# A change to a kernel

A Trainium2 kernel in raw Bass. Each change is traced through the code before it is run; then its result is given, and at the end why.

## The inputs

From the reference program:

~~~python
kernel_name = 'mk_xattn_ffn_d1_seqx_r2_7a18c0'
~~~

The reference program's inputs, by name, type and shape:

~~~text
x: float32 [16, 512, 512]
ctx_1024: float32 [16, 77, 512]
mask_Bx1xSxS2_ik0: int32 [16, 1, 512, 77]
L0_xattn_w_q: float32 [512, 512]
L0_xattn_b_q: float32 [512]
L0_xattn_w_k: float32 [512, 512]
L0_xattn_b_k: float32 [512]
L0_xattn_w_v: float32 [512, 512]
L0_xattn_b_v: float32 [512]
L0_xattn_w_out: float32 [512, 512]
L0_xattn_b_out: float32 [512]
L0_ffn_ln_gamma: float32 [512]
L0_ffn_ln_beta: float32 [512]
L0_ffn_fc1_q: int32 [512, 2048]
L0_ffn_fc1_scales: float32 [4, 2048]
L0_ffn_fc1_bias: float32 [2048]
L0_ffn_fc2_q: int32 [2048, 512]
L0_ffn_fc2_scales: float32 [16, 512]
L0_ffn_fc2_bias: float32 [512]
~~~

## The kernel

This version passes the check below. Parts that the changes do not touch are left out, as marked.

~~~python
from contextlib import ExitStack
import concourse.bass as bass
from concourse import mybir
F32 = mybir.dt.float32
F32R = mybir.dt.float32r
I32 = mybir.dt.int32
ALU = mybir.AluOpType
ACT = mybir.ActivationFunctionType
AX = mybir.AxisListType
P = 128
HI, LO = 0, 1
PASSES = ((HI, HI), (HI, LO), (LO, HI))
BATCH, SEQ, DM = 16, 512, 512
KEYS = 77
HEADS, DK = 16, 32
FF = 2048
EPS = 1e-5
ZERO_POINT = 128.0
SCALE = float(DK) ** -0.5
MASKED = -1.0e30
TT = SEQ // P
KT = DM // P
HG = P // DK
GK = HG * KEYS
NF = FF // P
CUTS = (0, 103, 206, GK)
CTX = BATCH * KEYS
# ... lines 28 to 34 stand in the diff
        for j in range(HG):
            a, b = max(CUTS[t], j * KEYS), min(CUTS[t + 1], (j + 1) * KEYS)
            if a < b:
                out.append((t, a - CUTS[t], a - j * KEYS, b - a, j))
    return out
def wait(eng, sem, value):
    if isinstance(value, int) and value <= 0:
        return
    eng.wait_ge(sem, value)
def by_parity(b, par):
    return b - par if par else b
def one(ap, b):
    return ap[b:b + 1] if isinstance(b, int) else ap[bass.ds(b, 1)]
def keys_and_values(nc, outer, ctxT, wT, b_k, b_v, k_dram, v_dram, w_q, w_o, k_diag, v_diag):
# ... lines 49 to 51 left out
    with ExitStack() as ctx:
        def sb(name, shape, dt=F32):
            return ctx.enter_context(nc.sbuf_tensor(name, shape, dt))
        def sem(name):
            return ctx.enter_context(nc.semaphore(name))
        raw = [sb(f"w_raw{i}", [P, KT, DM]) for i in range(2)]
        ctx_raw = [sb(f"ctx_raw{i}", [P, KT, CHUNK]) for i in range(2)]
        w_k = sb("w_k", [P, 2, KT, DM], F32R)
        w_v = sb("w_v", [P, 2, KT, DM], F32R)
        ctx_s = sb("ctx_split", [P, 2, KT, CTX], F32R)
        bk = sb("bk_col", [P, KT])
        bv = sb("bv_row", [P, DM])
        k_out = [sb(f"k_out{i}", [P, 2, CHUNK], F32R) for i in range(2)]
        v32 = [sb(f"v32_{i}", [P, DM]) for i in range(2)]
        v_out = [sb(f"v_out{i}", [P, 2, DM], F32R) for i in range(2)]
        bank = [ctx.enter_context(nc.psum_tensor(f"kv_bank{i}", [P, 512], F32)) for i in range(4)]
        split_to = [w_k, w_v, w_q, w_o]
        factor = [1.0, 1.0, SCALE, 1.0]
        w_in = [sem(f"w_in{i}") for i in range(4)]
        c_in = [sem(f"ctx_in{i}") for i in range(NC)]
        bias_in = sem("kv_bias_in")
        w_hi, w_lo = sem("kv_w_hi"), sem("kv_w_lo")
        c_hi, c_lo = sem("ctx_hi"), sem("ctx_lo")
        full = sem("kv_full")
        k_hi, k_lo = sem("k_hi"), sem("k_lo")
        v_sum, v_hi, v_lo = sem("v_sum"), sem("v_hi"), sem("v_lo")
        k_kept = [sem(f"k_kept{i}") for i in range(2)]
        v_kept = [sem(f"v_kept{i}") for i in range(2)]
        block = ctx.enter_context(nc.Block())
        NK = NC * KT
        @block.sync
        def _(sp):
            def load_w(i):
                sp.dma_start(raw[i % 2][:, :, :], wT[i].rearrange("(k p) n -> p k n", p=P)).then_inc(w_in[i], 16)
# ... lines 86 to 92 left out
            sp.dma_start(bv[:, :], b_v.partition_broadcast(P)).then_inc(bias_in, 16)
# ... lines 94 to 122 left out
        def _(act):
            def hi_w(i):
                act.wait_ge(w_in[i], 16)
                nc.scalar.activation(split_to[i][:, HI, :, :], raw[i % 2][:, :, :], ACT.Copy,
                                     scale=factor[i]).then_inc(w_hi, 1)
            def hi_ctx(c):
                act.wait_ge(c_in[c], 16)
                nc.scalar.activation(ctx_s[:, HI, :, c * CHUNK:(c + 1) * CHUNK], ctx_raw[c % 2][:, :, :],
                                     ACT.Copy).then_inc(c_hi, 1)
# ... lines 132 to 138 left out
            for n in range(NK):
# ... lines 140 to 143 left out
                nc.scalar.activation(k_out[n % 2][:, HI, :], bank[n % 4][:, 0:CHUNK], ACT.Identity,
                                     bias=bk[:, g:g + 1]).then_inc(k_hi, 1)
                if n in (4, 8):
                    hi_w(1 + n // 4)
            for r, (row, rows) in enumerate(ROWS):
# ... lines 149 to 151 left out
                nc.scalar.activation(v_out[r % 2][0:rows, HI, :], v32[r % 2][0:rows, :], ACT.Copy).then_inc(v_hi, 1)
        @block.vector
        def _(dve):
            def lo_w(i):
                dve.wait_ge(w_hi, i + 1)
                nc.vector.scalar_tensor_tensor(
                    out=split_to[i][:, LO, :, :], in0=raw[i % 2][:, :, :], scalar=factor[i],
                    in1=split_to[i][:, HI, :, :].bitcast(F32), op0=ALU.mult, op1=ALU.subtract).then_inc(w_lo, 1)
            def lo_ctx(c):
                dve.wait_ge(c_hi, c + 1)
                cols = slice(c * CHUNK, (c + 1) * CHUNK)
                nc.vector.tensor_tensor(ctx_s[:, LO, :, cols], ctx_raw[c % 2][:, :, :],
                                        ctx_s[:, HI, :, cols].bitcast(F32), ALU.subtract).then_inc(c_lo, 1)
# ... lines 165 to 170 left out
            for n in range(NK):
                g = n % KT
                dve.wait_ge(k_hi, n + 1)
                nc.vector.scalar_tensor_tensor(
                    out=k_out[n % 2][:, LO, :], in0=bank[n % 4][:, 0:CHUNK], scalar=bk[:, g:g + 1],
                    in1=k_out[n % 2][:, HI, :].bitcast(F32), op0=ALU.add, op1=ALU.subtract).then_inc(k_lo, 1)
                if n in (4, 8):
                    lo_w(1 + n // 4)
            def lo_v(r):
                rows = ROWS[r][1]
                dve.wait_ge(v_hi, r + 1)
                nc.vector.tensor_tensor(v_out[r % 2][0:rows, LO, :], v32[r % 2][0:rows, :],
                                        v_out[r % 2][0:rows, HI, :].bitcast(F32), ALU.subtract).then_inc(v_lo, 1)
            for r, (row, rows) in enumerate(ROWS):
                dve.wait_ge(full, NK + r + 1)
                wait(dve, v_lo, r - 1)
                nc.vector.tensor_tensor(v32[r % 2][0:rows, :], bank[(NK + r) % 4][0:rows, :], bv[0:rows, :],
                                        ALU.add).then_inc(v_sum, 1)
# ... lines 189 to 192 left out
        def _(pe):
            for n in range(NK):
# ... lines 195 to 201 left out
                for i, (s, m) in enumerate(PASSES):
                    for k in range(KT):
                        mm = nc.tensor.matmul(bank[n % 4][:, 0:CHUNK], w_k[:, s, k, g * P:(g + 1) * P],
                                              ctx_s[:, m, k, c * CHUNK:(c + 1) * CHUNK],
                                              start=(i == 0 and k == 0), stop=(i == 2 and k == KT - 1))
                mm.then_inc(full, 1)
            pe.wait_ge(w_lo, 2)
            for r, (row, rows) in enumerate(ROWS):
# ... lines 210 to 213 left out
                for i, (s, m) in enumerate(PASSES):
                    for k in range(KT):
                        mm = nc.tensor.matmul(bank[(NK + r) % 4][0:rows, :], ctx_s[:, s, k, row:row + rows],
# ... lines 217 to 241 left out
def attention(nc, x, mask, b_q, b_o, ident_dram, k_dram, v_dram, x2_dram, w_q, w_o, k_diag, v_diag):
    with ExitStack() as ctx:
        def sb(name, shape, dt=F32):
            return ctx.enter_context(nc.sbuf_tensor(name, shape, dt))
        def sem(name):
            return ctx.enter_context(nc.semaphore(name))
        ident = sb("ident", [P, P])
# ... lines 249 to 270 left out
        bias = sb("bias", [P, 2, TT, KEYS])
        score = ctx.enter_context(nc.psum_tensor("score", [P, TT, 512], F32))
        work = [ctx.enter_context(nc.psum_tensor(f"work{i}", [P, 512], F32)) for i in range(2)]
        tbank = [ctx.enter_context(nc.psum_tensor(f"tbank{i}", [P, 512], F32)) for i in range(2)]
        const_in = sem("const_in")
# ... lines 276 to 279 left out
        half_set, ln_own, var_done, rstd_done, ln_done, xn_done = (
            sem(n) for n in ("half_set", "ln_own", "var_done", "rstd_done", "ln_done", "xn_done"))
# ... lines 282 to 284 left out
        x_hi, q_hi, a_hi = sem("x_hi"), sem("q_hi"), sem("a_hi")
# ... lines 286 to 288 left out
        def run(eng, start, body, end):
            start()
            body(0, 0)
            body(1, 1)
            with eng.Fori(1, BATCH // 2 - 1) as pair:
                body(pair * 2, 0)
                body(pair * 2 + 1, 1)
            body(BATCH - 2, 0)
            body(LAST, 1)
            end()
        def exists(b):
            return not isinstance(b, int) or 0 <= b < BATCH
# ... lines 301 to 365 left out
            def end():
                store_x2(LAST - 1, 3)
                for t in range(TT):
                    load_res(LAST, t)
                for t in range(TT):
                    store_x2(LAST, t)
                for t in range(TT):
                    sp.wait_ge(x2_out[t], 16 * BATCH)
# ... lines 374 to 376 left out
            def finish_ln(b):
                if exists(b):
                    pool.wait_ge(var_done, b * 2 + 2)
                    wait(pool, xn_done, b * TT)
                    nc.gpsimd.tensor_tensor(rstd[:, :], var_eps[:, :], minus_half[:, :], ALU.pow).then_inc(rstd_done, 1)
                    pool.wait_ge(rstd_done, b + 1)
                    nc.gpsimd.tensor_tensor(shift[:, :], neg_mean[:, :], rstd[:, :], ALU.mult).then_inc(ln_done, 1)
# ... lines 384 to 410 left out
            def end():
                for t in range(TT):
                    add_bo(LAST, t)
# ... lines 414 to 455 left out
            def a_his(b, par, g):
                if exists(b):
                    act.wait_ge(work_full, ordinal(f"V{g}", b) + 1)
                    if g == 0 and exists(b - 2):
                        act.wait_ge(work_full, ordinal("O3", b - 2) + 1)
                    nc.scalar.activation(aT[:, par, HI, g, :], work[bank_of(f"V{g}", b)][:, :],
                                         ACT.Copy).then_inc(a_hi, 1)
# ... lines 463 to 498 left out
            def end():
                a_his(LAST, 1, 3)
            run(act, start, body, end)
        @block.vector
        def _(dve):
            def token_stats(b, tiles):
                if exists(b):
                    if tiles[0] == 0:
                        dve.wait_ge(x_in, b * 16 + 16)
                        wait(dve, ln_done, b)
                    for t in tiles:
                        nc.vector.bn_stats(stats[:, t, :], x_sb[:, t, :]).then_inc(ln_own, 1)
# ... lines 511 to 540 left out
            def a_los(b, par, g):
                if exists(b):
                    dve.wait_ge(a_hi, b * KT + (g + 1))
                    nc.vector.tensor_tensor(aT[:, par, LO, g, :], work[bank_of(f"V{g}", b)][:, :],
                                            aT[:, par, HI, g, :].bitcast(F32), ALU.subtract).then_inc(work_free, 1)
# ... lines 546 to 602 left out
            def body(b, par):
# ... lines 604 to 637 left out
            def end():
                project(LAST - 1, 3)
                a_los(LAST, 1, 3)
                for t in range(TT):
                    project(LAST, t)
            run(dve, start, body, end)
        @block.tensor
        def _(pe):
            def free_bank(what, b):
                wait(pe, work_free, ordinal(what, b) - 1)
                return work[bank_of(what, b)]
            def free_tile_bank(what, b):
                wait(pe, t_lo, ordinal(what, b) - 1)
                return tbank[bank_of(what, b)]
            def transpose_x(b, k):
                if exists(b):
                    if k == 0:
                        pe.wait_ge(xn_done, b * TT + TT)
                    to = free_tile_bank(f"A{k}", b)
                    for t in range(TT):
                        mm = nc.tensor.transpose(to[:, t * P:(t + 1) * P], x_sb[:, t, k * P:(k + 1) * P],
                                                 ident[:, :])
                    mm.then_inc(t_full, 1)
            def queries(b, g):
                if exists(b):
                    to = free_bank(f"Q{g}", b)
                    if g == 0:
                        pe.wait_ge(t_lo, ordinal("A3", b) + 1)
                    for i, (s, m) in enumerate(PASSES):
                        for k in range(KT):
                            mm = nc.tensor.matmul(to[:, :], w_q[:, s, k, g * P:(g + 1) * P], xT[:, m, k, :],
                                                  start=(i == 0 and k == 0), stop=(i == 2 and k == KT - 1))
                    mm.then_inc(work_full, 1)
            def scores(b, par, g):
                if exists(b):
                    pe.wait_ge(work_free, ordinal(f"Q{g}", b) + 1)
                    if g == 0:
                        pe.wait_ge(k_in[par], by_parity(b, par) * (8 * HG) + 16 * HG)
                    wait(pe, masked, b * KT + g)
                    for t in range(TT):
                        for i, (s, m) in enumerate(PASSES):
                            mm = nc.tensor.matmul(score[:, t, 0:GK], qT[:, g % 2, s, t * P:(t + 1) * P],
                                                  k_diag[:, par, m * KT + g, :], start=(i == 0), stop=(i == 2))
                    mm.then_inc(score_full, 1)
            def transpose_p(b, g, t):
                if t == 0:
                    pe.wait_ge(normed, b * KT + (g + 1))
                to = free_tile_bank(f"T{g}{t}", b)
                for tt in range(TT):
                    mm = nc.tensor.transpose(to[0:CUTS[t + 1] - CUTS[t], tt * P:(tt + 1) * P],
                                             prob[:, g, tt, CUTS[t]:CUTS[t + 1]], ident[:, :])
                mm.then_inc(t_full, 1)
            def weigh_values(b, par, g):
                if exists(b):
                    to = free_bank(f"V{g}", b)
                    pe.wait_ge(t_lo, ordinal(f"T{g}2", b) + 1)
                    if g == 0:
                        pe.wait_ge(v_in[par], (by_parity(b, par) + 2) * (8 * len(value_pieces())))
                    for t in range(3):
                        n = CUTS[t + 1] - CUTS[t]
                        for i, (s, m) in enumerate(PASSES):
                            mm = nc.tensor.matmul(to[:, :], v_diag[0:n, par, t, s * KT + g, :],
                                                  pT[0:n, g % 2, m, t, :],
                                                  start=(t == 0 and i == 0), stop=(t == 2 and i == 2))
                    mm.then_inc(work_full, 1)
            def project(b, par, t):
                if exists(b):
                    to = free_bank(f"O{t}", b)
                    if t == 0:
                        pe.wait_ge(work_free, ordinal("V3", b) + 1)
                    for i, (s, m) in enumerate(PASSES):
                        for g in range(KT):
                            mm = nc.tensor.matmul(to[:, :], aT[:, par, s, g, t * P:(t + 1) * P], w_o[:, m, g, :],
                                                  start=(i == 0 and g == 0), stop=(i == 2 and g == KT - 1))
                    mm.then_inc(work_full, 1)
            def start():
                pe.wait_ge(const_in, 48)
# ... lines 715 to 725 left out
            def body(b, par):
# ... lines 727 to 746 left out
                        weigh_values(b, par, g - 1)
            def end():
                project(LAST - 1, 0, 3)
                weigh_values(LAST, 1, 3)
                for t in range(TT):
                    project(LAST, 1, t)
            run(pe, start, body, end)
def feed_forward(nc, x2_dram, out, ident_dram, gamma, beta, q1, s1, b1, q2, s2, b2):
    with ExitStack() as ctx:
        def sb(name, shape, dt=F32):
# ... lines 757 to 779 stand in the diff
        carrier = sb("carrier3", [P, 2])
        h_scale, h_shift = rstds[:, 1, :], sb("h_shift", [P, TT])
        u_scale, u_shift = sb("u_scale", [P, TT]), sb("u_shift", [P, TT])
        y = sb("y", [P, 2, SEQ])
# ... lines 784 to 809 stand in the diff
            body(1, 1)
            with eng.Fori(1, BATCH // 2 - 1) as pair:
                body(pair * 2, 0)
                body(pair * 2 + 1, 1)
            body(BATCH - 2, 0)
            body(LAST, 1)
            end()
        def exists(b):
# ... lines 818 to 829 stand in the diff
                if exists(b):
                    if exists(b - 2):
                        sp.wait_ge(out_kept[par], by_parity(b, par) * (8 * TT))
                    sp.dma_start(x2[:, par, :, :], one(x2_dram, b).rearrange("o (t p) n -> (o p) t n", p=P)
                                 ).then_inc(x2_in[par], 16)
            def store(b, par):
                if exists(b):
                    for t in range(TT):
                        sp.wait_ge(out_ready, b * TT + (t + 1))
# ... lines 839 to 868 stand in the diff
                    store(b - 1, 1 - par)
                    load_x2(b + 1, 1 - par)
            def end():
                store(LAST, 1)
                for i in range(2):
                    sp.wait_ge(out_kept[i], 8 * TT * BATCH)
            run(sp, start, body, end)
        @block.gpsimd
        def _(pool):
            def residual(b, par):
                if exists(b):
                    for t in range(TT):
                        pool.wait_ge(r_done, b * TT + (t + 1))
                        nc.gpsimd.tensor_tensor(x2[:, par, t, :], x2[:, par, t, :], b2_half[:, :],
                                                ALU.add).then_inc(res_done, 1)
            def finish_ln(b):
                if exists(b):
                    pool.wait_ge(var_done, b * 3 + 3)
                    wait(pool, r_done, b * TT)
                    nc.gpsimd.tensor_tensor(rstds[:, :, :], var_eps[:, :, :], minus_half[:, :, :],
                                            ALU.pow).then_inc(rstd_done, 1)
                    pool.wait_ge(rstd_done, b + 1)
                    nc.gpsimd.tensor_tensor(h_shift[:, :], neg_mean[:, :], h_scale, ALU.mult).then_inc(ln_done, 1)
# ... lines 892 to 1001 stand in the diff
                        nc.vector.bn_aggr(mv[:, t, :], stats[:, t, :]).then_inc(own, 1)
                    mean, var = mv[:, :, 0], mv[:, :, 1]
                    dve.wait_ge(own, b * 8 + 8)
                    nc.vector.tensor_scalar(var_eps[:, 0, :], var, EPS, None, ALU.add).then_inc(var_done, 1)
# ... lines 1006 to 1081 stand in the diff
            def transpose_h(b, k):
# ... lines 1083 to 1119 stand in the diff
                    pe.wait_ge(w2_lo, f + 1)
                for t in range(TT):
                    if f == 0 and exists(b - 1):
                        pe.wait_ge(out_ready, b * TT + (t - 3))
                    for i, (s, m) in enumerate(PASSES):
                        mm = nc.tensor.matmul(acc[:, t, :], a[:, f % 2, s, t * P:(t + 1) * P], w2[:, m, f, :],
# ... lines 1126 to 1150 stand in the diff
              out):
    k_dram = nc.dram_tensor("k_kept_dram", (BATCH, P, 2, KT, KEYS), F32R, kind="Internal").ap()
    v_dram = nc.dram_tensor("v_kept_dram", (CTX, 2 * DM), F32R, kind="Internal").ap()
    x2_dram = nc.dram_tensor("x2_kept_dram", (BATCH, SEQ, DM), F32, kind="Internal").ap()
    with ExitStack() as ctx:
        w_q = ctx.enter_context(nc.sbuf_tensor("w_q", [P, 2, KT, DM], F32R))
        w_o = ctx.enter_context(nc.sbuf_tensor("w_o", [P, 2, KT, DM], F32R))
        k_diag = ctx.enter_context(nc.sbuf_tensor("k_diag", [P, 2, 2 * KT, GK], F32R))
        v_diag = ctx.enter_context(nc.sbuf_tensor("v_diag", [P, 2, 3, 2 * KT, P], F32R))
        keys_and_values(nc, ctx, ctxT, (wkT, wvT, wqT, woT), b_k, b_v, k_dram, v_dram, w_q, w_o, k_diag, v_diag)
        attention(nc, x, mask, b_q, b_o, ident, k_dram, v_dram, x2_dram, w_q, w_o, k_diag, v_diag)
    feed_forward(nc, x2_dram, out, ident, gamma, beta, q1, s1, b1, q2, s2, b2)
def kernel(x, ctx_1024, mask_Bx1xSxS2_ik0, L0_xattn_w_q, L0_xattn_b_q, L0_xattn_w_k, L0_xattn_b_k, L0_xattn_w_v,
           L0_xattn_b_v, L0_xattn_w_out, L0_xattn_b_out, L0_ffn_ln_gamma, L0_ffn_ln_beta, L0_ffn_fc1_q,
           L0_ffn_fc1_scales, L0_ffn_fc1_bias, L0_ffn_fc2_q, L0_ffn_fc2_scales, L0_ffn_fc2_bias):
    import numpy as np
    import concourse.bacc as bacc
    from concourse.bass_utils import run_bass_kernel_spmd
    def column(v):
        return np.asarray(v).reshape(-1, P).T
    arrays = {
        "x": x,
        "ctxT": np.asarray(ctx_1024).reshape(CTX, DM).T,
        "mask": np.asarray(mask_Bx1xSxS2_ik0).reshape(BATCH, SEQ, KEYS),
        "wqT": np.asarray(L0_xattn_w_q).T,
        "b_q": column(L0_xattn_b_q),
        "wkT": np.asarray(L0_xattn_w_k).T,
        "b_k": column(L0_xattn_b_k),
        "wvT": np.asarray(L0_xattn_w_v).T,
        "b_v": L0_xattn_b_v,
        "woT": np.asarray(L0_xattn_w_out).T,
        "b_o": L0_xattn_b_out,
        "identity": np.eye(P, dtype=np.float32),
# ... lines 1184 to 1190 stand in the diff
        "fc2_bias": L0_ffn_fc2_bias,
    }
    nc = bacc.Bacc("TRN2", target_bir_lowering=False, num_devices=1)
    given, args = {}, []
    for name, a in arrays.items():
        a = np.ascontiguousarray(a)
        given[f"in_{name}"] = a
        args.append(nc.dram_tensor(f"in_{name}", a.shape, mybir.dt.from_np(a.dtype), kind="ExternalInput").ap())
    out = nc.dram_tensor("out_x", (BATCH, SEQ, DM), F32, kind="ExternalOutput").ap()
    xattn_ffn(nc, *args, out)
    return run_bass_kernel_spmd(nc, [given], core_ids=[0]).results[0]["out_x"]
~~~

## The check

Each version is built for the chip and then run in the instruction-level simulator with its race detector on. The run must end, and the outputs must be finite and agree with the reference within bounds. A version can fail by a data race, a semaphore race, a deadlock, NaN or inf, wrong values, a read of memory that it has not written, or a refusal by the build. The simulator fills memory that was never written with NaN and refuses most reads of bytes that still belong to an earlier tile.

## Change 1, to the kernel above

~~~diff
--- before.py
+++ after.py
@@ -28,7 +28,7 @@
 CHUNK_B = 4
 CHUNK = CHUNK_B * KEYS
 LAST = BATCH - 1
-STAGED = 3
+LOADS = 4
 def value_pieces():
     out = []
     for t in range(3):
@@ -757,23 +757,22 @@
             return ctx.enter_context(nc.sbuf_tensor(name, shape, dt))
         def sem(name):
             return ctx.enter_context(nc.semaphore(name))
-        hT = [sb("hT0", [P, 2, KT, SEQ], F32R)]
-        stage_at = nc.sbuf_base
-        hT.append(sb("hT1", [P, 2, KT, SEQ], F32R))
-        h = sb("h", [P, TT, DM])
-        def staged(name, n, dt):
-            return [nc.alloc_sbuf_tensor_at(f"{name}{i}", [P, 512], dt, offset=stage_at + 2048 * (4 * i + n))
-                    for i in range(STAGED)]
-        q1_sb, q2_sb = staged("q1_sb", 0, I32), staged("q2_sb", 1, I32)
-        w1_f, w2_f = staged("w1_f", 2, F32), staged("w2_f", 3, F32)
-        w1 = sb("w1", [P, 2, KT, FF], F32R)
+        ident = sb("ident3", [P, P])
+        w1_at = nc.sbuf_base
+        w1 = sb("w1", [P, KT, FF], F32R)
+        w1_codes = nc.alloc_sbuf_tensor_at("w1_codes", [P, KT, FF], I32, offset=w1_at)
+        w2_at = nc.sbuf_base
         w2 = sb("w2", [P, 2, NF, DM], F32R)
-        ident = sb("ident3", [P, P])
+        w2_codes = nc.alloc_sbuf_tensor_at("w2_codes", [P, 2, NF, DM], I32, offset=w2_at)
+        w2_f = nc.alloc_sbuf_tensor_at("w2_f", [P, 2, NF, DM], F32, offset=w2_at)
+        hT = [sb(f"hT{i}", [P, 2, KT, SEQ], F32R) for i in range(2)]
         gam, bet = sb("gamma_col", [P, KT]), sb("beta_col", [P, KT])
-        b1_in = sb("b1_in", [P, NF])
-        b1_all, b1_half = sb("b1_all", [P, NF]), sb("b1_half", [P, NF])
+        s1_col = sb("s1_col", [P, KT, NF])
+        b1_col = sb("b1_col", [P, NF])
         b2_half = sb("b2_half", [P, DM])
         x2 = sb("x2", [P, 2, TT, DM])
+        h = sb("h", [P, TT, DM])
+        h_f = sb("h_f", [P, 2, SEQ])
         stats, mv = sb("stats3", [P, TT, 6]), sb("mv3", [P, TT, 2])
         var_eps, rstds = sb("var_eps3", [P, 2, TT]), sb("rstds", [P, 2, TT])
         neg_mean, minus_half = sb("neg_mean3", [P, TT]), sb("minus_half3", [P, 2, TT])
@@ -784,26 +783,26 @@
         th = sb("th", [P, 2, SEQ])
         a = sb("a", [P, 2, 2, SEQ], F32R)
         acc = ctx.enter_context(nc.psum_tensor("acc", [P, TT, 512], F32))
-        f_bank = [ctx.enter_context(nc.psum_tensor(f"f_bank{i}", [P, 512], F32)) for i in range(2)]
-        h_bank = [ctx.enter_context(nc.psum_tensor(f"h_bank{i}", [P, 512], F32)) for i in range(2)]
+        g_bank = [ctx.enter_context(nc.psum_tensor(f"g_bank{k}", [P, 512], F32)) for k in range(KT)]
         const_in, b2_done = sem("const_in3"), sem("b2_done")
-        w_in = [sem(f"w_in3_{i}") for i in range(STAGED)]
-        q_f, w_f, w1_hi, w1_lo, w2_hi, w2_lo = (sem(n) for n in ("q_f", "w_f", "w1_hi", "w1_lo", "w2_hi", "w2_lo"))
-        b1_full, b1_sum, b1_done = sem("b1_full"), sem("b1_sum"), sem("b1_done")
+        w_in = [sem(f"w_in3_{i}") for i in range(LOADS)]
+        w1_done, q_f, w_f, w2_hi, w2_lo = (sem(n) for n in ("w1_done", "q_f", "w_f", "w2_hi", "w2_lo"))
         x2_in = [sem(f"x2_in{i}") for i in range(2)]
         out_kept = [sem(f"out_kept{i}") for i in range(2)]
         half_set, own, var_done, rstd_done, ln_done = (
             sem(n) for n in ("half_set3", "ln_own3", "var_done3", "rstd_done3", "ln_done3"))
         h_done, r_done, res_done = sem("h_done"), sem("r_done"), sem("res_done")
-        h_full, h_hi, h_lo = sem("h_full"), sem("h_hi"), sem("h_lo")
-        f_full, th_done, y_done, a_done, a_hi, a_lo = (
-            sem(n) for n in ("f_full", "th_done", "y_done", "a_done", "a_hi3", "a_lo3"))
-        g_done, acc_full, out_ready = sem("g_done"), sem("acc_full"), sem("out_ready")
+        h_full, h_scaled, h_hi, h_lo = sem("h_full"), sem("h_scaled"), sem("h_hi"), sem("h_lo")
+        g_full, y_begun, added, th_done, a_done, a_hi, a_lo = (
+            sem(n) for n in ("g_full", "y_begun", "added", "th_done", "a_done", "a_hi3", "a_lo3"))
+        f2_done, acc_full, out_ready = sem("f2_done"), sem("acc_full"), sem("out_ready")
         block = ctx.enter_context(nc.Block())
         AHEAD = 2
-        IN_H = NF - 2
-        NEXT_LN = 3
-        NEXT_H = (6, 8, 10, 12)
+        ADDS = KT - 1
+        NEXT_STATS = {2: (0, 1), 3: (2, 3)}
+        NEXT_ROWS = {4: (0, 1), 5: (2, 3)}
+        NEXT_RES = {6: (0, 1), 7: (2, 3)}
+        NEXT_H = {8: 0, 9: 1, 11: 2, 13: 3}
         def run(eng, start, body, end):
             start()
             body(0, 0)
@@ -818,12 +817,8 @@
             return not isinstance(b, int) or 0 <= b < BATCH
         def first(b):
             return isinstance(b, int) and b == 0
-        def next_ln(b):
-            return NF - 4 if first(b) else NEXT_LN
-        def next_h(b, f):
-            if first(b):
-                return {NF - 2: (0, 1), NF - 1: (2, 3)}.get(f, ())
-            return (NEXT_H.index(f),) if f in NEXT_H else ()
+        def back(b, f, steps):
+            return (b, f - steps) if f >= steps else (b - 1, f - steps + NF)
         @block.sync
         def _(sp):
             def load_x2(b, par):
@@ -839,30 +834,24 @@
                         sp.dma_start(one(out, b)[:, t * P:(t + 1) * P, :].rearrange("o p n -> (o p) n"),
                                      x2[:, par, t, :]).then_inc(out_kept[par], 16)
             def load_w(f):
-                i = f % STAGED
-                if f >= STAGED:
-                    sp.wait_ge(w1_lo, f - STAGED + 1)
-                    sp.wait_ge(w2_lo, f - STAGED + 1)
-                    sp.wait_ge(b1_full, f - STAGED + 1)
-                elif f == STAGED - 1:
-                    sp.wait_ge(h_full, KT)
+                if f >= LOADS:
+                    sp.wait_ge(w2_lo, f - LOADS + 1)
                 cols = slice(f * P, (f + 1) * P)
-                sp.dma_start(q1_sb[i][:, :].rearrange("p (k n) -> p k n", n=P),
-                             q1.rearrange("(k p) n -> p k n", p=P)[:, :, cols]).then_inc(w_in[i], 16)
-                sp.dma_start(w1_f[i][:, :].rearrange("p (k n) -> p k n", n=P),
-                             s1[:, cols].partition_broadcast(P)).then_inc(w_in[i], 16)
-                sp.dma_start(q2_sb[i][:, :], q2[cols, :]).then_inc(w_in[i], 16)
-                sp.dma_start(w2_f[i][:, :], s2[f, :].partition_broadcast(P)).then_inc(w_in[i], 16)
+                sp.dma_start(w1_codes[:, :, cols], q1.rearrange("(k p) n -> p k n", p=P)[:, :, cols]
+                             ).then_inc(w_in[f % LOADS], 16)
+                sp.dma_start(w2_codes[:, LO, f, :], q2[cols, :]).then_inc(w_in[f % LOADS], 16)
+                sp.dma_start(w2_f[:, HI, f, :], s2[f, :].partition_broadcast(P)).then_inc(w_in[f % LOADS], 16)
             def start():
                 load_x2(0, 0)
                 load_w(0)
-                for to, of in ((ident, ident_dram), (gam, gamma), (bet, beta), (b1_in, b1)):
+                for to, of in ((ident, ident_dram), (gam, gamma), (bet, beta), (b1_col, b1)):
                     sp.dma_start(to[:, :], of).then_inc(const_in, 16)
+                sp.dma_start(s1_col[:, :, :], s1).then_inc(const_in, 16)
                 load_w(1)
                 sp.dma_start(b2_half[:, :], b2.partition_broadcast(P)).then_inc(const_in, 16)
                 load_w(2)
                 load_x2(1, 1)
-                for f in range(STAGED, NF):
+                for f in range(3, NF):
                     load_w(f)
             def body(b, par):
                 if not first(b):
@@ -892,110 +881,124 @@
                     nc.gpsimd.tensor_tensor(u_shift[:, :], neg_mean[:, :], rstds[:, 0, :], ALU.mult).then_inc(ln_done, 1)
                     nc.gpsimd.tensor_scalar(u_scale[:, :], rstds[:, 0, :], 1.0, None, ALU.add).then_inc(ln_done, 1)
             def dequantise(f):
-                i = f % STAGED
-                pool.wait_ge(w_in[i], 64 * (f // STAGED + 1))
-                for q in (q1_sb[i], q2_sb[i]):
-                    nc.gpsimd.tensor_scalar(q[:, :].bitcast(F32), q[:, :], -ZERO_POINT, None,
-                                            ALU.add).then_inc(q_f, 1)
-                for n, (q, w) in enumerate(((q1_sb[i], w1_f[i]), (q2_sb[i], w2_f[i]))):
-                    pool.wait_ge(q_f, 2 * f + n + 1)
-                    nc.gpsimd.tensor_tensor(w[:, :], q[:, :].bitcast(F32), w[:, :], ALU.mult).then_inc(w_f, 1)
+                cols = slice(f * P, (f + 1) * P)
+                pool.wait_ge(w_in[f % LOADS], 48 * (f // LOADS + 1))
+                nc.gpsimd.tensor_scalar(w1[:, :, cols], w1_codes[:, :, cols], -ZERO_POINT, None,
+                                        ALU.add).then_inc(w1_done, 1)
+                w = w2_f[:, LO, f, :]
+                nc.gpsimd.tensor_scalar(w, w2_codes[:, LO, f, :], -ZERO_POINT, None, ALU.add).then_inc(q_f, 1)
+                pool.wait_ge(q_f, f + 1)
+                nc.gpsimd.tensor_tensor(w, w, w2_f[:, HI, f, :], ALU.mult).then_inc(w_f, 1)
+            def h_los(b, par):
+                if exists(b):
+                    for k in range(KT):
+                        pool.wait_ge(h_hi, b * KT + (k + 1))
+                        nc.gpsimd.tensor_tensor(hT[par][:, LO, k, :], h_f[:, k % 2, :],
+                                                hT[par][:, HI, k, :].bitcast(F32), ALU.subtract).then_inc(h_lo, 1)
             def start():
                 nc.gpsimd.memset(minus_half[:, :, :], -0.5).then_inc(half_set, 1)
                 pool.wait_ge(half_set, 1)
                 finish_ln(0)
                 dequantise(0)
+                h_los(0, 0)
                 dequantise(1)
                 pool.wait_ge(b2_done, 1)
-                residual(0, 0)
             def body(b, par):
                 if first(b):
-                    for f in range(AHEAD, NF):
+                    for f in range(AHEAD, 2 * AHEAD):
                         dequantise(f)
-                finish_ln(b + 1)
+                    residual(0, 0)
+                    for f in range(2 * AHEAD, NF):
+                        dequantise(f)
+                        if f == 8:
+                            finish_ln(1)
+                else:
+                    finish_ln(b + 1)
                 residual(b + 1, 1 - par)
+                h_los(b + 1, 1 - par)
             run(pool, start, body, lambda: None)
         @block.scalar
         def _(act):
-            def make_h(b, par):
-                if exists(b):
-                    act.wait_ge(ln_done, b * 3 + 3)
-                    if exists(b - 1):
-                        act.wait_ge(h_full, b * KT)
-                    if isinstance(b, int) and b == 1:
-                        act.wait_ge(w1_lo, IN_H + 1)
-                        act.wait_ge(w2_lo, IN_H + 1)
-                        act.wait_ge(b1_full, IN_H + 1)
-                    for t in range(TT):
+            def make_h(b, par, tiles):
+                if exists(b):
+                    if tiles[0] == 0:
+                        act.wait_ge(ln_done, b * 3 + 3)
+                        if exists(b - 1):
+                            act.wait_ge(h_full, b * KT)
+                    for t in tiles:
                         nc.scalar.activation(h[:, t, :], x2[:, par, t, :], ACT.Identity,
                                              scale=rstds[:, 1, t:t + 1], bias=h_shift[:, t:t + 1]).then_inc(h_done, 1)
-            def make_r(b, par):
-                if exists(b):
-                    for t in range(TT):
+            def make_r(b, par, tiles):
+                if exists(b):
+                    for t in tiles:
                         act.wait_ge(h_done, b * TT + (t + 1))
                         nc.scalar.activation(x2[:, par, t, :], x2[:, par, t, :], ACT.Identity,
                                              scale=u_scale[:, t:t + 1], bias=u_shift[:, t:t + 1]).then_inc(r_done, 1)
             def h_his(b, par, k):
                 if exists(b):
                     act.wait_ge(h_full, b * KT + (k + 1))
-                    if isinstance(b, int) and b == 1:
-                        act.wait_ge(w1_lo, NF)
-                        act.wait_ge(w2_lo, NF)
-                        act.wait_ge(b1_full, NF)
-                    if exists(b - 2):
-                        act.wait_ge(f_full, (b - 1) * NF)
-                    nc.scalar.activation(hT[par][:, HI, k, :], h_bank[k % 2][:, :], ACT.Copy).then_inc(h_hi, 1)
+                    wait(act, h_lo, b * KT + (k - 1))
+                    nc.scalar.activation(h_f[:, k % 2, :], g_bank[k][:, :], ACT.Identity,
+                                         scale=gam[:, k:k + 1], bias=bet[:, k:k + 1]).then_inc(h_scaled, 1)
+                    act.wait_ge(h_scaled, b * KT + (k + 1))
+                    if k == 0 and exists(b - 2):
+                        act.wait_ge(g_full, (b - 1) * (NF * KT))
+                    nc.scalar.activation(hT[par][:, HI, k, :], h_f[:, k % 2, :], ACT.Copy).then_inc(h_hi, 1)
             def split_w(f):
-                act.wait_ge(w_f, 2 * f + 2)
-                for k in range(KT):
-                    nc.scalar.activation(w1[:, HI, k, f * P:(f + 1) * P], w1_f[f % STAGED][:, k * P:(k + 1) * P],
-                                         ACT.Copy, scale=gam[:, k:k + 1]).then_inc(w1_hi, 1)
-                nc.scalar.activation(w2[:, HI, f, :], w2_f[f % STAGED][:, :], ACT.Copy, scale=0.25).then_inc(w2_hi, 1)
-            def silu(b, f):
-                i = f % 2
+                act.wait_ge(w_f, f + 1)
+                nc.scalar.activation(w2[:, HI, f, :], w2_f[:, LO, f, :], ACT.Copy,
+                                     scale=0.25).then_inc(w2_hi, 1)
+            def begin(b, f):
                 n = b * NF + f
-                act.wait_ge(f_full, n + 1)
-                if first(b):
-                    act.wait_ge(b1_done, f + 1)
+                act.wait_ge(g_full, n * KT + 1)
                 wait(act, a_lo, n - 1)
-                nc.scalar.activation(th[:, i, :], f_bank[i][:, :], ACT.Tanh, scale=0.5,
-                                     bias=b1_half[:, f:f + 1]).then_inc(th_done, 1)
-                nc.scalar.activation(y[:, i, :], f_bank[i][:, :], ACT.Identity,
-                                     bias=b1_all[:, f:f + 1]).then_inc(y_done, 1)
+                nc.scalar.activation(y[:, f % 2, :], g_bank[0][:, :], ACT.Identity, scale=s1_col[:, 0, f:f + 1],
+                                     bias=b1_col[:, f:f + 1]).then_inc(y_begun, 1)
+            def tanh(b, f):
+                n = b * NF + f
+                act.wait_ge(added, (n + 1) * ADDS)
+                nc.scalar.activation(th[:, f % 2, :], y[:, f % 2, :], ACT.Tanh, scale=0.5).then_inc(th_done, 1)
             def a_his(b, f):
-                n = b * NF + f
-                act.wait_ge(a_done, n + 1)
-                wait(act, g_done, n - 1)
-                nc.scalar.activation(a[:, f % 2, HI, :], y[:, f % 2, :], ACT.Copy).then_inc(a_hi, 1)
+                if exists(b):
+                    n = b * NF + f
+                    act.wait_ge(a_done, n + 1)
+                    wait(act, f2_done, n - 1)
+                    nc.scalar.activation(a[:, f % 2, HI, :], y[:, f % 2, :], ACT.Copy).then_inc(a_hi, 1)
             def start():
-                act.wait_ge(const_in, 80)
-                make_h(0, 0)
+                act.wait_ge(const_in, 96)
+                make_h(0, 0, range(TT))
                 split_w(0)
                 for k in range(KT):
                     h_his(0, 0, k)
                 split_w(1)
-                make_r(0, 0)
+                make_r(0, 0, range(TT))
             def body(b, par):
                 for f in range(NF):
+                    if f - 1 in NEXT_H:
+                        h_his(b + 1, 1 - par, NEXT_H[f - 1])
+                    begin(b, f)
+                    a_his(*back(b, f, 1))
                     if first(b) and f + AHEAD < NF:
                         split_w(f + AHEAD)
-                    silu(b, f)
-                    a_his(b, f)
-                    if f == next_ln(b) + 1:
-                        make_h(b + 1, 1 - par)
-                    if f == next_ln(b) + 2:
-                        make_r(b + 1, 1 - par)
-                    for k in next_h(b, f):
-                        h_his(b + 1, 1 - par, k)
-            run(act, start, body, lambda: None)
+                    if f in NEXT_ROWS:
+                        make_h(b + 1, 1 - par, NEXT_ROWS[f])
+                    if f in NEXT_RES:
+                        make_r(b + 1, 1 - par, NEXT_RES[f])
+                    tanh(b, f)
+            def end():
+                a_his(LAST, NF - 1)
+            run(act, start, body, end)
         @block.vector
         def _(dve):
-            def layernorms(b, par):
-                if exists(b):
-                    dve.wait_ge(x2_in[par], by_parity(b, par) * 8 + 16)
-                    wait(dve, ln_done, b * 3)
-                    for t in range(TT):
+            def token_stats(b, par, tiles):
+                if exists(b):
+                    if tiles[0] == 0:
+                        dve.wait_ge(x2_in[par], by_parity(b, par) * 8 + 16)
+                        wait(dve, ln_done, b * 3)
+                    for t in tiles:
                         nc.vector.bn_stats(stats[:, t, :], x2[:, par, t, :]).then_inc(own, 1)
+            def layernorms(b):
+                if exists(b):
                     dve.wait_ge(own, b * 8 + 4)
                     nc.vector.tensor_copy(carrier[:, 1:2], carrier[:, 0:1])
                     for t in range(TT):
@@ -1006,76 +1009,69 @@
                     nc.vector.tensor_scalar(var_eps[:, 1, :], var, 1.0 + EPS, EPS * EPS,
                                             ALU.mult, ALU.add).then_inc(var_done, 1)
                     nc.vector.tensor_scalar(neg_mean[:, :], mean, -1.0, None, ALU.mult).then_inc(var_done, 1)
-            def h_los(b, par, k):
-                if exists(b):
-                    dve.wait_ge(h_hi, b * KT + (k + 1))
-                    nc.vector.tensor_tensor(hT[par][:, LO, k, :], h_bank[k % 2][:, :],
-                                            hT[par][:, HI, k, :].bitcast(F32), ALU.subtract).then_inc(h_lo, 1)
             def split_w(f):
-                i = f % STAGED
-                dve.wait_ge(w1_hi, KT * (f + 1))
-                for k in range(KT):
-                    ins = nc.vector.scalar_tensor_tensor(
-                        out=w1[:, LO, k, f * P:(f + 1) * P], in0=w1_f[i][:, k * P:(k + 1) * P],
-                        scalar=gam[:, k:k + 1], in1=w1[:, HI, k, f * P:(f + 1) * P].bitcast(F32),
-                        op0=ALU.mult, op1=ALU.subtract)
-                ins.then_inc(w1_lo, 1)
                 dve.wait_ge(w2_hi, f + 1)
-                nc.vector.scalar_tensor_tensor(out=w2[:, LO, f, :], in0=w2_f[i][:, :], scalar=0.25,
+                nc.vector.scalar_tensor_tensor(out=w2[:, LO, f, :], in0=w2_f[:, LO, f, :], scalar=0.25,
                                                in1=w2[:, HI, f, :].bitcast(F32),
                                                op0=ALU.mult, op1=ALU.subtract).then_inc(w2_lo, 1)
-            def finish_bias(f):
-                dve.wait_ge(b1_full, f + 1)
-                nc.vector.tensor_tensor(b1_all[:, f:f + 1], h_bank[f % 2][:, f:f + 1], b1_in[:, f:f + 1],
-                                        ALU.add).then_inc(b1_sum, 1)
-                dve.wait_ge(b1_sum, f + 1)
-                nc.vector.tensor_scalar(b1_half[:, f:f + 1], b1_all[:, f:f + 1], 0.5, None,
-                                        ALU.mult).then_inc(b1_done, 1)
+            def add_group(b, f, k):
+                n = b * NF + f
+                dve.wait_ge(g_full, n * KT + (k + 1))
+                if k == 1:
+                    dve.wait_ge(y_begun, n + 1)
+                else:
+                    dve.wait_ge(added, n * ADDS + (k - 1))
+                nc.vector.scalar_tensor_tensor(out=y[:, f % 2, :], in0=g_bank[k][:, :], scalar=s1_col[:, k, f:f + 1],
+                                               in1=y[:, f % 2, :], op0=ALU.mult, op1=ALU.add).then_inc(added, 1)
             def activate(b, f):
-                i, n = f % 2, b * NF + f
-                dve.wait_ge(th_done, n + 1)
-                dve.wait_ge(y_done, n + 1)
-                nc.vector.scalar_tensor_tensor(out=y[:, i, :], in0=th[:, i, :], scalar=1.0, in1=y[:, i, :],
-                                               op0=ALU.add, op1=ALU.mult).then_inc(a_done, 1)
-                dve.wait_ge(a_hi, n + 1)
-                nc.vector.tensor_tensor(a[:, i, LO, :], y[:, i, :], a[:, i, HI, :].bitcast(F32),
-                                        ALU.subtract).then_inc(a_lo, 1)
-            def outputs(b, par):
-                if exists(b):
-                    for t in range(TT):
+                if exists(b):
+                    dve.wait_ge(th_done, b * NF + (f + 1))
+                    nc.vector.scalar_tensor_tensor(out=y[:, f % 2, :], in0=th[:, f % 2, :], scalar=1.0,
+                                                   in1=y[:, f % 2, :], op0=ALU.add, op1=ALU.mult).then_inc(a_done, 1)
+            def a_los(b, f):
+                if exists(b):
+                    dve.wait_ge(a_hi, b * NF + (f + 1))
+                    nc.vector.tensor_tensor(a[:, f % 2, LO, :], y[:, f % 2, :], a[:, f % 2, HI, :].bitcast(F32),
+                                            ALU.subtract).then_inc(a_lo, 1)
+            def outputs(b, par, tiles):
+                if exists(b):
+                    for t in tiles:
                         if t < TT - 1:
                             dve.wait_ge(acc_full, b * (TT - 1) + (t + 1))
                         else:
-                            dve.wait_ge(g_done, b * NF + NF)
+                            dve.wait_ge(f2_done, b * NF + NF)
                         dve.wait_ge(res_done, b * TT + (t + 1))
                         nc.vector.tensor_tensor(x2[:, par, t, :], acc[:, t, :], x2[:, par, t, :],
                                                 ALU.add).then_inc(out_ready, 1)
             def start():
                 nc.vector.memset(carrier[:, 0:1], 0.0)
-                dve.wait_ge(const_in, 80)
-                layernorms(0, 0)
+                dve.wait_ge(const_in, 96)
+                token_stats(0, 0, range(TT))
+                layernorms(0)
                 nc.vector.tensor_scalar(b2_half[:, :], b2_half[:, :], 0.5, None, ALU.mult).then_inc(b2_done, 1)
                 split_w(0)
-                for k in range(KT):
-                    h_los(0, 0, k)
-                finish_bias(0)
                 split_w(1)
-                finish_bias(1)
             def body(b, par):
                 for f in range(NF):
+                    activate(*back(b, f, 1))
+                    if f == 2:
+                        outputs(b - 1, 1 - par, (0, 1))
+                    add_group(b, f, 1)
+                    a_los(*back(b, f, 1))
+                    if f == 2:
+                        outputs(b - 1, 1 - par, (2, 3))
+                    add_group(b, f, 2)
                     if first(b) and f + AHEAD < NF:
                         split_w(f + AHEAD)
-                    if f == 1:
-                        outputs(b - 1, 1 - par)
-                    activate(b, f)
-                    if f == next_ln(b):
-                        layernorms(b + 1, 1 - par)
-                    for k in next_h(b, f):
-                        h_los(b + 1, 1 - par, k)
-                    if first(b) and f + AHEAD < NF:
-                        finish_bias(f + AHEAD)
+                    add_group(b, f, 3)
+                    if f in NEXT_STATS:
+                        token_stats(b + 1, 1 - par, NEXT_STATS[f])
+                    if f == max(NEXT_STATS):
+                        layernorms(b + 1)
             def end():
-                outputs(LAST, 1)
+                activate(LAST, NF - 1)
+                a_los(LAST, NF - 1)
+                outputs(LAST, 1, range(TT))
             run(dve, start, body, end)
         @block.tensor
         def _(pe):
@@ -1083,37 +1079,31 @@
                 if exists(b):
                     if k == 0:
                         pe.wait_ge(h_done, b * TT + TT)
-                        if isinstance(b, int) and b == 1:
-                            pe.wait_ge(b1_done, NF)
-                    wait(pe, h_lo, b * KT + (k - 1))
                     for t in range(TT):
-                        mm = nc.tensor.transpose(h_bank[k % 2][:, t * P:(t + 1) * P], h[:, t, k * P:(k + 1) * P],
+                        mm = nc.tensor.transpose(g_bank[k][:, t * P:(t + 1) * P], h[:, t, k * P:(k + 1) * P],
                                                  ident[:, :])
                     mm.then_inc(h_full, 1)
-            def beta_bias(f):
-                pe.wait_ge(w_f, 2 * f + 1)
-                if f < 2:
-                    pe.wait_ge(h_lo, KT - 1 + f)
+            def group_used(b, f, k):
+                if k == 0:
+                    wait(pe, y_begun, b * NF + (f + 1))
                 else:
-                    pe.wait_ge(b1_sum, f - 1)
-                for k in range(KT):
-                    mm = nc.tensor.matmul(h_bank[f % 2][:, f:f + 1], w1_f[f % STAGED][:, k * P:(k + 1) * P],
-                                          bet[:, k:k + 1], start=(k == 0), stop=(k == KT - 1))
-                mm.then_inc(b1_full, 1)
+                    wait(pe, added, (b * NF + f) * ADDS + k)
             def fc1(b, par, f):
-                n = b * NF + f
                 if f == 0:
                     pe.wait_ge(h_lo, b * KT + KT)
                 if first(b):
-                    pe.wait_ge(w1_lo, f + 1)
-                wait(pe, y_done, n - 1)
-                for i, (s, m) in enumerate(PASSES):
-                    for k in range(KT):
-                        mm = nc.tensor.matmul(f_bank[f % 2][:, :], w1[:, s, k, f * P:(f + 1) * P],
-                                              hT[par][:, m, k, :],
-                                              start=(i == 0 and k == 0), stop=(i == 2 and k == KT - 1))
-                mm.then_inc(f_full, 1)
+                    pe.wait_ge(w1_done, f + 1)
+                for k in range(KT):
+                    group_used(*back(b, f, 1), k)
+                    if f and NEXT_H.get(f - 1) == k and exists(b + 1):
+                        pe.wait_ge(h_scaled, (b + 1) * KT + (k + 1))
+                    for part in (HI, LO):
+                        mm = nc.tensor.matmul(g_bank[k][:, :], w1[:, k, f * P:(f + 1) * P], hT[par][:, part, k, :],
+                                              start=(part == HI), stop=(part == LO))
+                    mm.then_inc(g_full, 1)
             def fc2(b, f):
+                if not exists(b):
+                    return
                 n = b * NF + f
                 pe.wait_ge(a_lo, n + 1)
                 if first(b):
@@ -1126,25 +1116,20 @@
                                               start=(f == 0 and i == 0), stop=(f == NF - 1 and i == 2))
                     if f == NF - 1 and t < TT - 1:
                         mm.then_inc(acc_full, 1)
-                mm.then_inc(g_done, 1)
+                mm.then_inc(f2_done, 1)
             def start():
-                pe.wait_ge(const_in, 80)
+                pe.wait_ge(const_in, 96)
                 for k in range(KT):
                     transpose_h(0, k)
-                beta_bias(0)
-                beta_bias(1)
             def body(b, par):
                 for f in range(NF):
                     fc1(b, par, f)
-                    if f:
-                        fc2(b, f - 1)
-                    elif exists(b - 1):
-                        fc2(b - 1, NF - 1)
-                    if first(b) and f + AHEAD < NF:
-                        beta_bias(f + AHEAD)
-                    for k in next_h(b, f):
-                        transpose_h(b + 1, k)
+                    fc2(*back(b, f, 2))
+                    if f in NEXT_H and exists(b + 1):
+                        group_used(b, f, NEXT_H[f])
+                        transpose_h(b + 1, NEXT_H[f])
             def end():
+                fc2(LAST, NF - 2)
                 fc2(LAST, NF - 1)
             run(pe, start, body, end)
 def xattn_ffn(nc, x, ctxT, mask, wqT, b_q, wkT, b_k, wvT, b_v, woT, b_o, ident, gamma, beta, q1, s1, b1, q2, s2, b2,
@@ -1184,7 +1169,7 @@
         "gamma": column(L0_ffn_ln_gamma),
         "beta": column(L0_ffn_ln_beta),
         "fc1_q": L0_ffn_fc1_q,
-        "fc1_scales": L0_ffn_fc1_scales,
+        "fc1_scales": np.asarray(L0_ffn_fc1_scales).reshape(KT, NF, P).transpose(2, 0, 1),
         "fc1_bias": column(L0_ffn_fc1_bias),
         "fc2_q": L0_ffn_fc2_q,
         "fc2_scales": L0_ffn_fc2_scales,
~~~

### Trace

1. Inventory, in diff order.
   - Constants: `STAGED` becomes `LOADS = 4`.
   - Allocation: `w1` is one plane and `w1_codes` shares its bytes. `w2_codes` and `w2_f` share `w2`'s bytes. `s1_col`, `b1_col` and `h_f` are new. `g_bank[0..3]` replaces `f_bank` and `h_bank`.
   - Semaphores and schedule: `w1_done`, `h_scaled`, `g_full`, `y_begun`, `added` and `f2_done` are new; `NEXT_*` tables and `back` are added.
   - Sync: three DMAs per load, `s1` added, constants total 96.
   - GpSimd: in-place dequantise, plus `h_los`.
   - ScalarE: split `make_h`/`make_r`, `h_his`, `begin`, `tanh`, late `a_his`.
   - VectorE: `add_group`, late `activate`/`a_los`, split `outputs`.
   - TensorE: `group_used`, per-group `fc1`, `fc2` two steps late.
   - Host: `fc1_scales` reshaped.

2. Space. The large tiles are `w1` 32 KiB, `w2` 64, `hT` 32, `x2` 16, `h` 8, `a` 8, `h_f`, `y` and `th` 4 each, `b2_half` 2: about 174 KiB plus small columns. The Trainium skill's SBUF page gives about 208 KiB usable. `acc` takes four banks and `g_bank` four, which is exactly eight.

3. Arithmetic. Old `s1[:, cols]` had KT rows, so a scale belongs to (k-group, output column). `reshape(KT, NF, P).transpose(2, 0, 1)` gives `s1_col[p, k, f]`, the scale of output f*128+p, and that output sits on partition p of `g_bank[k]`. Gamma and beta now act in `h_f`, the bias enters once in `begin`, and (tanh+1)*y with 0.25 in `w2` is as before. Codes minus 128 are small integers, so one F32R plane holds `w1` and the HI and LO activation passes suffice.

4. Are the weight aliases safe? Codes land in `w2` LO and scales in `w2` HI. GpSimd subtracts in LO, waits `q_f >= f+1`, and multiplies by HI. ScalarE overwrites HI only after `w_f >= f+1`, when the scales have been read. VectorE rewrites LO element for element after `w2_hi >= f+1`. TensorE waits `w1_done` and `w2_lo` while `first(b)` holds; `back` keeps b=0 for the late f=14 and 15, so `fc2` still waits then. Every byte is written before it is read.

5. Load counts. Load 4 reuses `w_in[0]` after `w2_lo >= 1`, which follows GpSimd's wait for 48. Its wait is 96, and load 12 needs 192. No later set can fill an earlier wait. Constants: four of 16, then `s1`, then `b2_half`, 96 in all, and every waiter asks 96.

6. Can the first batch deadlock? ScalarE at f=4 has issued `split_w(6)` and then waits `ln_done >= 6`. GpSimd supplies that after `dequantise(8)`. Load 8 needs `w2_lo >= 5`, from `split_w(4)` on VectorE at f=2, which is already behind. `var_done >= 6` comes from VectorE at f=3, where `split_w(5)` needs only ScalarE's f=3. `residual(0, 0)` precedes `dequantise(4)` and needs `make_r` from `start`. Later, ScalarE at f=12 needs `h_lo >= 5`, after `dequantise(15)`; load 15 needs `w2_lo >= 12`, from f=9. `residual(1)` needs `make_r` at f=6 and 7. All of these lie earlier.

7. Group banks. For b=0, f=0 the `group_used` values are 0, -2, -1, 0, hence skipped; `h_lo >= 4` covers the transposed data in the banks. At b=0, f=1: `y_begun >= 1`, then `added >= 1, 2, 3`. VectorE's add k brings `added` to n*3+k, so each bank is drained before reuse. At b=1, f=0, `back` gives (0, 15): `y_begun >= 16` and `added >= 46, 47, 48`, the right last readers.

8. Do the next transposes collide with these banks? At f=8 TensorE waits `y_begun >= b*16+9` and writes `g_bank[0]`. ScalarE at f=9 scales it before `begin(b, 9)`, and `fc1(b, 9)` waits `h_scaled >= (b+1)*4+1` before overwriting. Keys 9, 11 and 13 do likewise with banks 1, 2 and 3. At f=13, `group_used` needs all of add 13; before it VectorE needs `a_los(12)`, hence `a_hi`, hence `fc2(10)`, and TensorE has already issued `fc2(11)`. No cycle forms. In the last batch both transpose and wait are skipped by `exists(b + 1)`.

9. `h_f` and `hT`. `h_his(b, k)` waits `h_lo >= b*4+k-1`. For b=1: 3, 4, 5, 6, naming the last GpSimd reader of each of the two slots. ScalarE rereads `h_f` after `h_scaled`. The `hT[par]` overwrite waits `g_full >= (b-1)*64`, all of batch b-2. GpSimd's operands are all in SBUF.

10. `y`, `th`, `a`. `begin(n)` waits `a_lo >= n-1`, so n-2's final reader of the slot is done, and its `th` reader earlier. `add_group` orders read-modify-write through `y_begun`, then `added`; `tanh` waits 3(n+1). `a_his(n)` waits `f2_done >= n-1`, so `fc2(n-2)` has released the slot. VectorE's LO write follows `a_hi`.

11. The late `fc2` at a batch boundary. TensorE runs `fc2(b-1, 15)` after `fc1(b, 1)`. VectorE takes outputs 0 and 1 at f=2 after `activate(b, 1)`, then 2 and 3 after `a_los(b, 1)`, whose `a_hi` needs `f2_done >= b*16`, already met. `fc2(b, 0)` follows `fc1(b, 2)` and waits `out_ready` per tile. VectorE's `add_group(b, 2, 1)` between them needs only `fc1(b, 2)` from TensorE, besides ScalarE's `begin(b, 2)`. Could the next `x2` load stall? The stores follow those outputs and statistics start after `add_group(b, 2, 3)`, so the chain runs forward.

12. LayerNorm and drain. `token_stats` waits the prior `ln_done`, `make_h` waits `h_full` for the old transposes, and `finish_ln` waits `r_done` for the old scales. At the end TensorE runs `fc2` 14 and 15, ScalarE `a_his(15)` needing f=13 done, and VectorE the remaining activation and all four outputs.

13. Forecast. No fault was found. The riskiest new access is the next batch's transpose into a live `g_bank[k]`; it is closed by `group_used(b, f, NEXT_H[f])` before and `pe.wait_ge(h_scaled, (b + 1) * KT + (k + 1))` after. What remains is builder acceptance of GpSimd F32R outputs, which the Trainium skill does not address. A pass is expected.

Verdict before the run: it passes the check (chance of passing: 83 in 100).

### Result

The version passed the check.

## Why change 1 passed

A near version failed with a semaphore race:

~~~text
SemaphoreRace: Pool (I-5343) waits for semaphore $165 w1_in >= 48, which can be met by SP (I-5119) (incremented it to 48) and also by SP (I-5127) (incremented it to 80): on hardware the wait may pass after either.
~~~

From that version to this one (the hunks that bear on the fault; one other is left out):

~~~diff
--- before.py
+++ after.py
@@ -29,4 +29,5 @@
 CHUNK = CHUNK_B * KEYS
 LAST = BATCH - 1
+LOADS = 4
 def value_pieces():
     out = []
@@ -785,5 +786,5 @@
         g_bank = [ctx.enter_context(nc.psum_tensor(f"g_bank{k}", [P, 512], F32)) for k in range(KT)]
         const_in, b2_done = sem("const_in3"), sem("b2_done")
-        w1_in, w2_in = sem("w1_in"), sem("w2_in")
+        w_in = [sem(f"w_in3_{i}") for i in range(LOADS)]
         w1_done, q_f, w_f, w2_hi, w2_lo = (sem(n) for n in ("w1_done", "q_f", "w_f", "w2_hi", "w2_lo"))
         x2_in = [sem(f"x2_in{i}") for i in range(2)]
@@ -834,11 +835,11 @@
                                      x2[:, par, t, :]).then_inc(out_kept[par], 16)
             def load_w(f):
-                if f >= 2 * AHEAD:
-                    sp.wait_ge(w2_lo, f - 2 * AHEAD + 1)
+                if f >= LOADS:
+                    sp.wait_ge(w2_lo, f - LOADS + 1)
                 cols = slice(f * P, (f + 1) * P)
                 sp.dma_start(w1_codes[:, :, cols], q1.rearrange("(k p) n -> p k n", p=P)[:, :, cols]
-                             ).then_inc(w1_in, 16)
-                sp.dma_start(w2_codes[:, LO, f, :], q2[cols, :]).then_inc(w2_in, 16)
-                sp.dma_start(w2_f[:, HI, f, :], s2[f, :].partition_broadcast(P)).then_inc(w2_in, 16)
+                             ).then_inc(w_in[f % LOADS], 16)
+                sp.dma_start(w2_codes[:, LO, f, :], q2[cols, :]).then_inc(w_in[f % LOADS], 16)
+                sp.dma_start(w2_f[:, HI, f, :], s2[f, :].partition_broadcast(P)).then_inc(w_in[f % LOADS], 16)
             def start():
                 load_x2(0, 0)
@@ -882,8 +883,7 @@
             def dequantise(f):
                 cols = slice(f * P, (f + 1) * P)
-                pool.wait_ge(w1_in, 16 * (f + 1))
+                pool.wait_ge(w_in[f % LOADS], 48 * (f // LOADS + 1))
                 nc.gpsimd.tensor_scalar(w1[:, :, cols], w1_codes[:, :, cols], -ZERO_POINT, None,
                                         ALU.add).then_inc(w1_done, 1)
-                pool.wait_ge(w2_in, 32 * (f + 1))
                 w = w2_f[:, LO, f, :]
                 nc.gpsimd.tensor_scalar(w, w2_codes[:, LO, f, :], -ZERO_POINT, None, ALU.add).then_inc(q_f, 1)
~~~

The place that could most easily have broken is the weight stream. Several loads are in flight, and GpSimd must know that its own load has landed. The near version counted every load of `q1` codes on `w1_in` and waited `16 * (f + 1)`. The message's `>= 48` is that wait at f=2. The increment to 48 is load 2's, and the increment to 80 is load 4's, which was issued after only `w2_lo >= 1`. Nothing ordered load 4 after the wait at f=2, nor after the increments of load 2 that the wait counts. `w2_in`, waited at `32 * (f + 1)`, had the same form; the message does not name it.

The passing version uses `w_in[f % LOADS]` and waits `48 * (f // LOADS + 1)`. Before load f reuses a counter, `sp.wait_ge(w2_lo, f - LOADS + 1)` holds. `w2_lo` follows `w2_hi`, then `w_f`, then GpSimd's wait on load f-4. So the earlier wait has passed before the counter can rise again. The three DMAs of one load share a counter, but the wait asks for all 48.

The deciding rule comes from the message: a wait must not be reachable by an increment that it does not count, unless that increment is ordered after the wait or after the increments that it counts. The Trainium skill's DMA page supports it: a DMA's 16 increments come from engines that finish independently, so two DMAs in flight on one semaphore can pass a wait early.

The trace in hindsight. The forecast was right. Step 5 decided it: load 4 reuses `w_in[0]` only after `w2_lo >= 1`, with waits of 48, 96 and finally 192 for load 12; these recount correctly. Step 8 also closes a real risk: `h_his` stands before `begin(b, 9)`, whose `g_full` needs the first matmul group of `fc1(b, 9)`, which itself waits for `h_scaled`. The opposite order would wait in a circle (not run in this version). The pass settles step 13's doubt for this check: the build accepts the GpSimd writes into F32R tiles. It does not settle what a chip does with them.

To carry over. When DMA loads are streamed several deep and each is waited for by itself, check that each counting semaphore has only one load in flight, and that its reuse waits on something that follows the consumer's wait for the earlier load, or that load's own increments.
